# A change to a kernel

A Trainium2 kernel in raw Bass. Each change is traced through the code before it is run; then its result is given, and at the end why.

## The inputs

From the reference program:

~~~python
kernel_name = 'mk_flamingo_gated_d4_seqx_r8_6b99dd'
~~~

The reference program's inputs, by name, type and shape:

~~~text
x: float32 [8, 256, 128]
ctx_1024: float32 [8, 512, 128]
itok_BxS_8_8191: int32 [8, 256]
itok_BxS2_1_8191: int32 [8, 512]
mask_BxSxS2_if1: int32 [8, 256, 512]
mask_SxS2_bk0: bool [256, 512]
mask_BxS2_bk1: bool [8, 512]
g_xattn: float32 [4]
g_ffn: float32 [4]
L0_xattn_Wq: float32 [128, 128]
L0_xattn_bq: float32 [128]
L0_xattn_Wk: float32 [128, 128]
L0_xattn_bk: float32 [128]
L0_xattn_Wv: float32 [128, 128]
L0_xattn_bv: float32 [128]
L0_xattn_Wo: float32 [128, 128]
L0_xattn_bo: float32 [128]
L0_ffn_Wg: float32 [128, 8]
L0_ffn_W1: float32 [8, 128, 512]
L0_ffn_b1: float32 [8, 512]
L0_ffn_W2: float32 [8, 512, 128]
L0_ffn_b2: float32 [8, 128]
L1_xattn_w_query: float32 [128, 16, 64]
L1_xattn_b_query: float32 [16, 1, 64]
L1_xattn_w_value: float32 [128, 16, 64]
L1_xattn_b_value: float32 [16, 1, 64]
L1_xattn_w_key: float32 [128, 16, 64]
L1_xattn_b_key: float32 [16, 1, 64]
L1_xattn_w_projection: float32 [16, 128, 64]
L1_xattn_b_projection: float32 [1, 128]
L1_ffn_rhs: float32 [128, 128]
L2_xattn_W_q: float32 [128, 128]
L2_xattn_W_k: float32 [128, 128]
L2_xattn_W_v: float32 [128, 128]
L2_xattn_W_o: float32 [128, 128]
L2_ffn_router_W: float32 [128, 15]
L2_ffn_router_b: float32 [15]
L2_ffn_sW1: float32 [128, 128]
L2_ffn_sb1: float32 [128]
L2_ffn_sW2: float32 [128, 128]
L2_ffn_sb2: float32 [128]
L2_ffn_eW1: float32 [15, 128, 128]
L2_ffn_eb1: float32 [15, 128]
L2_ffn_eW2: float32 [15, 128, 128]
L2_ffn_eb2: float32 [15, 128]
L3_xattn_Wq: float32 [128, 128]
L3_xattn_bq: float32 [128]
L3_xattn_Wk: float32 [128, 128]
L3_xattn_bk: float32 [128]
L3_xattn_Wv: float32 [128, 128]
L3_xattn_bv: float32 [128]
L3_xattn_Wo: float32 [128, 128]
L3_xattn_bo: float32 [128]
L3_ffn_weight: float32 [128, 128]
L3_ffn_bias: float32 [128]
~~~

## The kernel

This version passes the check below. Parts that the changes do not touch are left out, as marked.

~~~python
from contextlib import ExitStack
import numpy as np
import concourse.bass as bass
from concourse import mybir
P = 128
B, S, S2, D = 8, 256, 512, 128
NTILE = B * S // P
QT = S // P
KT = S2 // P
CHUNK = 512
NCHUNK = B * S // CHUNK
HEADS = 16
BIG = 2.0 ** 100
# ... lines 14 to 16 left out
I32 = mybir.dt.int32
U8 = mybir.dt.uint8
# ... lines 19 to 22 left out
class Phase:
# ... lines 24 to 31 left out
    def sb(self, name, shape, dt=F32):
        return self.stack.enter_context(self.nc.sbuf_tensor(f"{self.name}_{name}", shape, dt))
    def ps(self, name, shape, dt=F32):
        return self.stack.enter_context(self.nc.psum_tensor(f"{self.name}_{name}", shape, dt))
    def sem(self, name):
        handle = self.nc.alloc_semaphore(f"{self.name}_{name}")
        Phase.used.append(handle)
        return handle
# ... lines 40 to 44 left out
    def block(self):
        return self.nc.Block(no_gpsimd_drain=True)
class Resident:
    pass
# ... lines 49 to 55 left out
            def _(sp):
                sp.dma_start(raw_gates[:, 0:4], io["g_xattn"].partition_broadcast(P)).then_inc(gates_in, 16)
                sp.dma_start(raw_gates[:, 4:8], io["g_ffn"].partition_broadcast(P)).then_inc(gates_in, 16)
                sp.dma_start(res.ident[:], io["c_ident"]).then_inc(loaded, 16)
                sp.dma_start(res.X[:], io["x"].rearrange("(t p) d -> p t d", p=P)).then_inc(loaded, 16)
                sp.wait_ge(loaded, 32)
            @block.scalar
            def _(act):
                act.wait_ge(gates_in, 32)
                act.activation(res.gates[:], raw_gates[:], ACT.Tanh).then_inc(gates_done, 1)
                act.wait_ge(gates_done, 1)
            @block.vector
            def _(dve):
                dve.memset(res.ones[:], 1.0).then_inc(ones_done, 1)
                dve.memset(res.onesb[:], 1.0).then_inc(ones_done, 1)
                dve.wait_ge(loaded, 32)
                dve.tensor_copy(res.identb[:], res.ident[:]).then_inc(cast_done, 1)
                dve.wait_ge(cast_done, 1)
                dve.wait_ge(ones_done, 2)
def norm_phase(nc, io, res, name, transposed=True):
    with Phase(nc, name) as ph:
# ... lines 77 to 86 left out
        xn_done, turned, copied = ph.sem("xn_done"), ph.sem("turned"), ph.sem("copied")
# ... lines 88 to 113 left out
            def _(act):
                act.wait_ge(var_done, 1)
                act.activation(std[:], var_eps[:], ACT.Sqrt).then_inc(std_done, 1)
                if transposed:
                    for c in range(NCHUNK):
                        act.wait_ge(turned, c + 1)
                        act.copy(res.xnT[:, c * CHUNK:(c + 1) * CHUNK], psT[c % 2][:]).then_inc(copied, 1)
                    act.wait_ge(copied, NCHUNK)
            @block.tensor
            def _(pe):
                if transposed:
                    for c in range(NCHUNK):
                        if c >= 2:
                            pe.wait_ge(copied, c - 1)
                        for k in range(4):
                            t = 4 * c + k
                            pe.wait_ge(xn_done, t + 1)
                            last = pe.transpose(psT[c % 2][:, k * P:(k + 1) * P], res.xn[:, t, :], res.ident[:])
                        last.then_inc(turned, 1)
def store_phase(nc, io, res):
    with Phase(nc, "store") as ph:
        stored = ph.sem("stored")
        with ph.block() as block:
            @block.sync
            def _(sp):
                sp.dma_start(io["out"].rearrange("(t p) d -> p t d", p=P), res.X[:]).then_inc(stored, 16)
                sp.wait_ge(stored, 16)
# ... lines 141 to 143 left out
def layer0_attention(nc, io, res):
    scale = 1.0 / float(np.sqrt(L0_E))
    with Phase(nc, "a0") as ph:
        Q = ph.sb("Q", [P, NTILE, D])
# ... lines 148 to 160 stand in the diff
        bkv = ph.sb("bkv", [P, 2, 2 * D])
        psQ = [ph.ps(f"psQ{i}", [P, CHUNK]) for i in range(2)]
        psKV = [ph.ps(f"psKV{i}", [P, 2, 2 * D]) for i in range(2)]
        w_in, ctx_in = ph.sem("w_in"), [ph.sem(f"ctx_in{i}") for i in range(4)]
        q_ready, kv_ready, q_out, kv_out = ph.sem("q_ready"), ph.sem("kv_ready"), ph.sem("q_out"), ph.sem("kv_out")
        n_w = 7
        with ph.block() as block:
            @block.sync
            def _(sp):
                sp.dma_start(wq[:], io["L0_WqT"]).then_inc(w_in, 16)
                sp.dma_start(wkv[:, 0:D], io["L0_WkT"]).then_inc(w_in, 16)
                sp.dma_start(wkv[:, D:2 * D], io["L0_WvT"]).then_inc(w_in, 16)
                sp.dma_start(bq[:], io["L0_bq"].partition_broadcast(P)).then_inc(w_in, 16)
                for j, name in enumerate(("L0_bk", "L0_bv")):
                    for two in range(2):
                        if j == 1 and two == 1:
                            continue
                        sp.dma_start(bkv[:, two, j * D:(j + 1) * D], io[name].partition_broadcast(P)).then_inc(w_in, 16)
                sp.dma_start(bkv[:, 1, D:2 * D], io["L0_bv"].partition_broadcast(P)).then_inc(ctx_in[0], 16)
# ... lines 180 to 182 left out
            def _(pe):
                pe.wait_ge(w_in, 16 * n_w)
                for t in range(NTILE):
                    if t % 4 == 0:
                        pe.wait_ge(ctx_in[t // 4], 32 if t == 0 else 16)
# ... lines 188 to 190 left out
                    pe.matmul(psQ[t % 2][:, 0:D], res.xnT[:, t * P:(t + 1) * P], wq[:], start=True, stop=True).then_inc(q_ready, 1)
                    for two in range(2):
                        last = pe.matmul(psKV[t % 2][:, two, :], ctxT[:, t, :, two], wkv[:], start=True, stop=True)
                    last.then_inc(kv_ready, 1)
            @block.vector
            def _(dve):
                dve.wait_ge(w_in, 16 * n_w)
                dve.wait_ge(ctx_in[0], 32)
                for t in range(NTILE):
                    dve.wait_ge(q_ready, t + 1)
                    dve.tensor_tensor(Q[:, t, :], psQ[t % 2][:, 0:D], bq[:], ALU.add).then_inc(q_out, 1)
# ... lines 202 to 208 stand in the diff
        m0 = [ph.sb(f"m0_{i}", full) for i in range(2)]
        sc = [ph.sb(f"sc_{i}", full) for i in range(2)]
        ex = [ph.sb(f"ex_{i}", full) for i in range(2)]
# ... lines 212 to 215 left out
        den = ph.sb("den", [P, rows])
        rec = ph.sb("rec", [P, rows])
        osum = ph.sb("osum", [P, 2, rows])
# ... lines 219 to 224 stand in the diff
        def kv_of(M, t, e):
            v = M[:, bass.ds(t, 1), :, :].rearrange("p o c (s h e) -> p e o h (c s)", h=L0_HEADS, e=L0_E)
            return v[:, e, :, :, :].to_broadcast(full)
        def flat(a):
            return a[:].rearrange("p l h s -> p (l h) s")
        with ph.block() as block:
            @block.gpsimd
            def _(pool):
                def products(t, b):
                    pool.tensor_tensor(m0[b][:], q_of(t, 0), kv_of(K, t, 0), ALU.mult).then_inc(m0_done, 1)
                def subtract(t, b):
                    pool.wait_ge(max_done, t + 1)
                    pool.tensor_tensor(flat(sc[b]), flat(sc[b]), mx[b][:].unsqueeze(2).to_broadcast([P, rows, L0_KEYS]),
                                       ALU.subtract).then_inc(sub_done, 1)
                def weighted(t, b):
                    pool.wait_ge(exp_done, t + 1)
                    pool.tensor_tensor(pv0[b][:], ex[b][:], kv_of(V, t, 0), ALU.mult).then_inc(pv0_done, 1)
# ... lines 242 to 249 left out
                subtract(0, 0)
                with pool.Fori(0, (NTILE - 2) // 2) as i:
                    for k in range(2):
# ... lines 253 to 264 stand in the diff
                    dve.tensor_tensor(m1[:], q_of(t, 1), kv_of(K, t, 1), ALU.mult).then_inc(m1_done, 1)
                    dve.wait_ge(m0_done, t + 1)
                    dve.wait_ge(m1_done, t + 1)
                    if not first:
                        dve.wait_ge(exp_done, t - 1)
                    dve.tensor_tensor(sc[b][:], m0[b][:], m1[:], ALU.add).then_inc(add_done, 1)
                    dve.wait_ge(add_done, t + 1)
                    dve.tensor_reduce(mx[b][:], flat(sc[b]), AX.X, ALU.max).then_inc(max_done, 1)
                def back(t, b):
                    dve.wait_ge(exp_done, t + 1)
                    dve.tensor_reduce(den[:], flat(ex[b]), AX.X, ALU.add).then_inc(den_done, 1)
                    dve.tensor_tensor(pv1[:], ex[b][:], kv_of(V, t, 1), ALU.mult).then_inc(pv1_done, 1)
# ... lines 277 to 296 left out
def project_out(nc, io, res, ph, O, wo_name, bo_name, gate):
    wo = ph.sb("wo", [P, D])
    bo = ph.sb("bo", [1, D])
    OT = [ph.sb(f"OT{i}", [P, CHUNK]) for i in range(2)]
    psT = [ph.ps(f"psT{i}", [P, CHUNK]) for i in range(2)]
    psY = [ph.ps(f"psY{i}", [P, CHUNK]) for i in range(2)]
    w_in, turned, copied, projected, added = (ph.sem(n) for n in ("w_in", "turned", "copied", "projected", "added"))
    with ph.block() as block:
        @block.sync
        def _(sp):
            sp.dma_start(wo[:], io[wo_name]).then_inc(w_in, 16)
            sp.dma_start(bo[:], io[bo_name].unsqueeze(0)).then_inc(w_in, 16)
# ... lines 309 to 330 left out
        def _(act):
            for c in range(NCHUNK):
                act.wait_ge(turned, c + 1)
                if c >= 2:
                    act.wait_ge(projected, c - 1)
                act.copy(OT[c % 2][:], psT[c % 2][:]).then_inc(copied, 1)
        @block.vector
        def _(dve):
            for c in range(NCHUNK):
                dve.wait_ge(projected, c + 1)
                x = res.X[:, 4 * c:4 * c + 4, :].rearrange("p t d -> p (t d)")
                dve.scalar_tensor_tensor(x, psY[c % 2][:], gate, x, ALU.mult, ALU.add).then_inc(added, 1)
            dve.wait_ge(added, NCHUNK)
def experts(nc, io, res, name, E, H, act_fn, weights, biases, out_bias, combine, gate_done=None):
# ... lines 345 to 347 left out
    with Phase(nc, name) as ph:
# ... lines 349 to 355 left out
        psY = [ph.ps(f"psY{i}", [P, 4, D]) for i in range(2)]
        w_in = [ph.sem(f"w_in{i}") for i in range(2)]
# ... lines 358 to 360 left out
        with ph.block() as block:
            @block.sync
            def _(sp):
                def load(e, b):
                    ds = bass.ds(e, 1)
# ... lines 366 to 456 left out
def route(nc, io, res, name, E, top_k, w_name, b_name, finish):
    EP = max(E, 8)
    with Phase(nc, name) as ph:
# ... lines 460 to 471 left out
        w_in, logits, biased, topped, shifted, exped, summed, inverted, normed = (
            ph.sem(n) for n in ("w_in", "logits", "biased", "topped", "shifted", "exped", "summed", "inverted", "normed"))
# ... lines 474 to 477 left out
            def _(sp):
                sp.dma_start(wg[:], io[w_name]).then_inc(w_in, 16)
                sp.dma_start(iota[:], io["c_iota"][0:E].partition_broadcast(P)).then_inc(w_in, 16)
                if b_name:
                    sp.dma_start(bg[:], io[b_name].partition_broadcast(P)).then_inc(w_in, 16)
            @block.tensor
            def _(pe):
                pe.wait_ge(w_in, 48 if b_name else 32)
                for t in range(NTILE):
                    last = pe.matmul(psL[:, t, :], res.xnT[:, t * P:(t + 1) * P], wg[:], start=True, stop=True)
                last.then_inc(logits, 1)
            @block.scalar
            def _(act):
                act.wait_ge(shifted, 1)
                act.activation(prob[:], prob[:], ACT.Exp).then_inc(exped, 1)
# ... lines 493 to 524 left out
def layer0_experts(nc, io, res):
    E, H, capacity = 8, 512, 256
    wide = [P, NTILE, E]
    with Phase(nc, "f0") as outer:
        combine = outer.sb("combine", [P, E, NTILE])
        def keep_by_capacity(ph, prob, val, onehot):
            tri = ph.sb("tri", [P, P])
# ... lines 532 to 535 left out
            first = ph.sb("first", [P, E])
# ... lines 537 to 542 left out
                def _(sp):
                    sp.dma_start(tri[:], io["c_tri"]).then_inc(tri_in, 16)
                @block.tensor
                def _(pe):
                    pe.wait_ge(tri_in, 16)
                    for k in range(2):
                        pe.matmul(psC[k][:], tri[:], onehot[:, k], start=True, stop=False, skip_group_check=True)
                        for t in range(NTILE - 1):
                            last = pe.matmul(psC[k][:, t + 1:, :], res.ones[:], onehot[:, k, t:t + 1, :].to_broadcast([P, NTILE - 1 - t, E]),
                                             start=False, stop=(t == NTILE - 2), skip_group_check=True)
                        last.then_inc(counted, 1)
                    for t in range(NTILE):
                        last = pe.matmul(psT[:], res.ones[:], onehot[:, 0, t, :], start=(t == 0), stop=(t == NTILE - 1))
                    last.then_inc(counted, 1)
# ... lines 557 to 584 left out
def layer2_experts(nc, io, res):
    E, top_k = 15, 3
    with Phase(nc, "f2") as outer:
        combine = outer.sb("combine", [P, E + 1, NTILE])
        def chosen(ph, prob, val, onehot):
            mask = ph.sb("mask", [P, NTILE, E])
            step = ph.sem("step")
            with ph.block() as block:
                @block.vector
                def _(dve):
                    dve.tensor_copy(combine[:, 0, :], res.gates[:, 6:7].to_broadcast([P, NTILE])).then_inc(step, 1)
                    dve.tensor_tensor(mask[:], onehot[:, 0], onehot[:, 1], ALU.add).then_inc(step, 1)
                    dve.wait_ge(step, 2)
                    dve.tensor_tensor(mask[:], mask[:], onehot[:, 2], ALU.add).then_inc(step, 1)
                    dve.wait_ge(step, 3)
                    dve.scalar_tensor_tensor(combine[:, 1:, :].rearrange("p e t -> p t e"), mask[:], res.gates[:, 6:7], prob[:],
                                             ALU.mult, ALU.mult).then_inc(step, 1)
                    dve.wait_ge(step, 4)
        route(nc, io, res, "f2r", E, top_k, "L2_router_W", "L2_router_b", chosen)
        experts(nc, io, res, "f2e", E + 1, D, ACT.Relu, (io["L2_W1"], io["L2_W2"]), io["L2_b1"], io["L2_b2"], combine)
HEAD_E = D // HEADS
PAIRS = HEADS // 2
PAIR_ROWS = 2 * HEAD_E
COMBOS = ((0, 0), (0, 1), (0, 2), (1, 0), (1, 1), (2, 0))
COMBO_ROWS = len(COMBOS) * PAIR_ROWS
RING = 3
V_COLS = 32
SLOT = HEAD_E + 1
QUAD = 4
# ... lines 614 to 697 stand in the diff
                    dve.tensor_tensor(rest[:], y[n % 2][:], p0, ALU.subtract).then_inc(split, 1)
                    dve.wait_ge(split, 4 * n + 2)
# ... lines 700 to 705 stand in the diff
                    dve.wait_ge(pos_split, 1)
                    dve.tensor_copy(p0, posf[:]).then_inc(pos_split, 1)
                    dve.wait_ge(pos_split, 2)
                    dve.tensor_tensor(posr[:], posf[:], p0, ALU.subtract).then_inc(pos_split, 1)
                    dve.wait_ge(pos_split, 3)
# ... lines 711 to 749 stand in the diff
        max_rest = ph.sb("max_rest", [HALF * QT, P])
        max_parts = [ph.sb(f"max_parts{i}", [HALF * QT, 3, P], BF16) for i in range(2)]
        probs = [ph.sb(f"probs{i}", [P, KT, S]) for i in range(2 * QUAD)]
        OT = ph.sb("OT", [P, 2, S])
        den, rec = ph.sb("den", [P, 4, 4, 2]), ph.sb("rec", [P, 4, 4, 2])
        A = ph.sb("A", [P, QT, D])
        AT = ph.sb("AT", [P, S])
        junk = [ph.sb(f"junk{i}", [P, S2], BF16) for i in range(2)]
        carrier = [ph.sb(f"carrier{i}", [P, 1]) for i in range(2)]
        if cfg.slopes:
# ... lines 760 to 816 stand in the diff
        max_scored, max_read = ph.sem("max_scored"), ph.sem("max_read")
        max_turned, max_split = ph.sem("max_turned"), ph.sem("max_split")
        max_in = [ph.sem(f"max_in{i}") for i in range(2)]
# ... lines 820 to 822 left out
        back_turned, back_copied, projected, added = (ph.sem(n) for n in ("back_turned", "back_copied", "projected", "added"))
# ... lines 824 to 833 left out
        with ph.block() as block:
# ... lines 835 to 1035 left out
            def _(dve):
# ... lines 1037 to 1058 left out
                def split_max(v, half):
                    done = (2 * v + half) * n_split
                    dve.wait_ge(max_turned, 2 * v + half + 1)
                    m, parts = psX[0:HALF * QT, 0:P], max_parts[half]
# ... lines 1063 to 1090 left out
                normalise(B - 1)
                add(B - 1)
                dve.wait_ge(added, B)
WIDE_E = 64
# ... lines 1095 to 1154 stand in the diff
        q_b = [ph.sb(f"q_b{i}", [P, S], BF16) for i in range(4)]
        values = [ph.sb(f"values{i}", [P, KT, WIDE_V]) for i in range(RING)]
        max_row = [ph.sb(f"max_row{i}", [P, HEADS * S], BF16) for i in range(RING)]
        mx = [ph.sb(f"mx{i}", [P, HEADS * QT]) for i in range(RING)]
        max_b = ph.sb("max_b", [HEADS * QT, P], BF16)
        probs = [ph.sb(f"probs{i}", [P, KT, S]) for i in range(4)]
        half_sum = [ph.sb(f"half_sum{i}", [P, 2, S]) for i in range(2)]
        key_sum = [ph.sb(f"key_sum{i}", [P, S]) for i in range(4)]
        rec = ph.sb("rec", [P, S])
        OT = ph.sb("OT", [P, W_PAIRS, S])
# ... lines 1165 to 1168 left out
        psY = ph.ps("psY", [P, CHUNK])
# ... lines 1170 to 1179 left out
        projected, added = ph.sem("projected"), ph.sem("added")
# ... lines 1181 to 1190 left out
        with ph.block() as block:
# ... lines 1192 to 1212 left out
            def _(pool):
                for r in range(RING):
                    pool.memset(max_row[r][:], 0.0).then_inc(zeroed, 1)
                def heads(w, first):
# ... lines 1217 to 1396 left out
def layer1_int8(nc, io, res):
    with Phase(nc, "q1") as ph:
# ... lines 1399 to 1401 left out
        wq = ph.sb("wq", [P, D], BF16)
# ... lines 1403 to 1410 left out
        psY = [ph.ps(f"psY{i}", [P, 4, D]) for i in range(2)]
        w_in, step, w_turned, w_copied = (ph.sem(n) for n in ("w_in", "step", "w_turned", "w_copied"))
        rounded, turned, copied, made, scaled, added = (ph.sem(n) for n in ("rounded", "turned", "copied", "made", "scaled", "added"))
        with ph.block() as block:
            @block.sync
            def _(sp):
                sp.dma_start(wT[:], io["L1_rhsT"]).then_inc(w_in, 16)
# ... lines 1418 to 1480 left out
            def _(act):
                for c in range(NCHUNK):
                    act.wait_ge(turned, c + 1)
                    act.copy(xq[:, c * CHUNK:(c + 1) * CHUNK], psT[c % 2][:]).then_inc(copied, 1)
def layer3_ternary(nc, io, res):
    with Phase(nc, "q3") as ph:
# ... lines 1487 to 1491 left out
        wq = ph.sb("wq", [P, D], BF16)
        bias = ph.sb("bias", [P, D])
# ... lines 1494 to 1499 left out
        psY = [ph.ps(f"psY{i}", [P, 4, D]) for i in range(2)]
        w_in, step, x_reduced, x_turned, x_topped, w_reduced, w_summed = (
            ph.sem(n) for n in ("w_in", "step", "x_reduced", "x_turned", "x_topped", "w_reduced", "w_summed"))
        rounded, ternary, turned, copied, made, scaled, added = (
# ... lines 1504 to 1506 left out
            def _(sp):
                sp.dma_start(w[:], io["L3_wT"]).then_inc(w_in, 16)
                sp.dma_start(bias[:], io["L3_bias"].partition_broadcast(P)).then_inc(w_in, 16)
# ... lines 1510 to 1568 left out
            def _(act):
                for c in range(NCHUNK):
                    act.wait_ge(turned, c + 1)
                    act.copy(xq[:, c * CHUNK:(c + 1) * CHUNK], psT[c % 2][:]).then_inc(copied, 1)
def more_layouts(a, io):
# ... lines 1574 to 1594 left out
    for part in range(3):
# ... lines 1596 to 1603 left out
    io["L1_bv"] = a["L1_xattn_b_value"].reshape(W_PAIRS, P).T
    io["L1_bp"] = a["L1_xattn_b_projection"]
def build(nc, io, stop=99, start=0):
    res = Resident()
    with Phase(nc, "res") as ph:
        res.X = ph.sb("X", [P, NTILE, D])
        res.xn = ph.sb("xn", [P, NTILE, D])
        res.xnT = ph.sb("xnT", [P, NTILE * P])
        res.gates = ph.sb("gates", [P, 8])
        res.ident = ph.sb("ident", [P, P])
# ... lines 1614 to 1619 stand in the diff
            lambda: (norm_phase(nc, io, res, "n1"), layer0_experts(nc, io, res)),
            lambda: (norm_phase(nc, io, res, "n2"), layer1_attention(nc, io, res)),
            lambda: (norm_phase(nc, io, res, "n3", transposed=False), layer1_int8(nc, io, res)),
# ... lines 1623 to 1635 left out
    io = {
        "x": a["x"].reshape(B * S, D),
        "ctxT": np.ascontiguousarray(a["ctx_1024"].reshape(B * S2, D).T),
        "g_xattn": a["g_xattn"], "g_ffn": a["g_ffn"],
        "c_ident": np.eye(P, dtype=np.float32),
    }
# ... lines 1642 to 1656 left out
    io = {n: nc.dram_tensor(f"in_{n}", v.shape, mybir.dt.from_np(v.dtype), kind="ExternalInput").ap() for n, v in arrays.items()}
# ... lines 1658 to 1661 left out
~~~

## The check

Each version is built for the chip and then run in the instruction-level simulator with its race detector on. The run must end, and the outputs must be finite and agree with the reference within bounds. A version can fail by a data race, a semaphore race, a deadlock, NaN or inf, wrong values, a read of memory that it has not written, or a refusal by the build. The simulator fills memory that was never written with NaN and refuses most reads of bytes that still belong to an earlier tile.

## Change 1, to the kernel above

~~~diff
--- before.py
+++ after.py
@@ -148,13 +148,13 @@
         K = ph.sb("K", [P, NTILE, 2, D])
         V = ph.sb("V", [P, NTILE, 2, D])
         O = ph.sb("O", [P, NTILE, D])
-        project_qkv_layer0(nc, io, res, Q, K, V)
-        attend_layer0(nc, Q, K, V, O, scale)
+        ctxT = ph.sb("ctxT", [P, NTILE, P, 2])
+        project_qkv_layer0(nc, io, res, Q, K, V, ctxT)
+        attend_layer0(nc, io, res, Q, K, V, O, ctxT, scale)
         with Phase(nc, "a0o") as po:
             project_out(nc, io, res, po, O, "L0_WoT", "L0_bo", res.gates[:, 0:1])
-def project_qkv_layer0(nc, io, res, Q, K, V):
+def project_qkv_layer0(nc, io, res, Q, K, V, ctxT):
     with Phase(nc, "a0p") as ph:
-        ctxT = ph.sb("ctxT", [P, NTILE, P, 2])
         wq = ph.sb("wq", [P, D])
         wkv = ph.sb("wkv", [P, 2 * D])
         bq = ph.sb("bq", [P, D])
@@ -202,7 +202,9 @@
                     dve.wait_ge(kv_ready, t + 1)
                     dve.tensor_tensor(K[:, t], psKV[t % 2][:, :, 0:D], bkv[:, :, 0:D], ALU.add).then_inc(kv_out, 1)
                     dve.tensor_tensor(V[:, t], psKV[t % 2][:, :, D:2 * D], bkv[:, :, D:2 * D], ALU.add).then_inc(kv_out, 1)
-def attend_layer0(nc, Q, K, V, O, scale):
+def attend_layer0(nc, io, res, Q, K, V, O, ctxT, scale):
+    n_chunks = B * S2 // CHUNK
+    fold_scale = 1.0 / float(np.sqrt(WIDE_E))
     full = [P, L0_GROUPS, L0_HEADS, L0_KEYS]
     rows = L0_GROUPS * L0_HEADS
     with Phase(nc, "a0a") as ph:
@@ -219,6 +221,21 @@
         m0_done, m1_done, add_done, max_done = (ph.sem(n) for n in ("m0_done", "m1_done", "add_done", "max_done"))
         sub_done, exp_done, pv0_done, pv1_done = (ph.sem(n) for n in ("sub_done", "exp_done", "pv0_done", "pv1_done"))
         den_done, rec_done, osum_done, norm_done = (ph.sem(n) for n in ("den_done", "rec_done", "osum_done", "norm_done"))
+        w1q, w1k = ph.sb("w1q", [WIDE_E, HEADS, D]), ph.sb("w1k", [WIDE_E, HEADS, D])
+        b1q, b1v, b1p = ph.sb("b1q", [WIDE_E, HEADS]), ph.sb("b1v", [P, W_PAIRS]), ph.sb("b1p", [1, D])
+        wk = [ph.sb(f"wk{i}", [P, D]) for i in range(2)]
+        bk = ph.sb("bk", [1, D])
+        minus_i = ph.sb("minus_i", [P, P], BF16)
+        parts = [ph.sb(f"parts{i}", [P, 3, CHUNK], BF16) for i in range(2)]
+        psG = [ph.ps(f"psG{i}", [P, 4, D]) for i in range(2)]
+        psB = ph.ps("psB", [P, HEADS])
+        psR = ph.ps("psR", [1, D])
+        psK = [ph.ps(f"psK{i}", [P, CHUNK]) for i in range(2)]
+        w_in, folded, fold_copied = ph.sem("w_in"), ph.sem("folded"), ph.sem("fold_copied")
+        minus_done = ph.sem("minus_done")
+        k_made, k_cut = [ph.sem(f"k_made{i}") for i in range(2)], [ph.sem(f"k_cut{i}") for i in range(2)]
+        k_stored = [ph.sem(f"k_stored{i}") for i in range(2)]
+        n_w = 10
         def q_of(t, e):
             v = Q[:, bass.ds(t, 1), :].rearrange("p o (l h e) -> p (o l) h e", h=L0_HEADS, e=L0_E)
             return v[:, :, :, e:e + 1].to_broadcast(full)
@@ -253,12 +270,86 @@
                         step(2 * i + 1 + k, (1 + k) % 2)
                 step(NTILE - 1, 1, last=True)
                 weighted(NTILE - 1, 1)
+            @block.sync
+            def _(sp):
+                sp.dma_start(w1q[:], io["L1_wq"].rearrange("n e d -> e n d")).then_inc(w_in, 16)
+                sp.dma_start(w1k[:], io["L1_wk"].rearrange("n e d -> e n d")).then_inc(w_in, 16)
+                sp.dma_start(b1q[:], io["L1_bq"]).then_inc(w_in, 16)
+                sp.dma_start(b1v[:], io["L1_bv"]).then_inc(w_in, 16)
+                sp.dma_start(b1p[:], io["L1_bp"]).then_inc(w_in, 16)
+                sp.dma_start(res.wv1[:], io["L1_wv"]).then_inc(w_in, 16)
+                sp.dma_start(res.wo1[:], io["L1_wo"].rearrange("(c p) d -> p c d", p=P)).then_inc(w_in, 16)
+                sp.dma_start(wk[0][:], io["L2_WkT"]).then_inc(w_in, 16)
+                sp.dma_start(wk[1][:], io["L3_WkT"]).then_inc(w_in, 16)
+                sp.dma_start(bk[:], io["L3_bk"].unsqueeze(0)).then_inc(w_in, 16)
+                sp.wait_ge(w_in, 16 * n_w)
+                with sp.Fori(0, n_chunks) as n:
+                    for l in range(2):
+                        sp.wait_ge(k_cut[l], 3 * n + 3)
+                        sp.dma_start(res.keys[l][bass.ds(n, 1)].rearrange("o c f k -> f (o c) k"), parts[l][:]).then_inc(k_stored[l], 16)
+                for l in range(2):
+                    sp.wait_ge(k_stored[l], 16 * n_chunks)
+            @block.tensor
+            def _(pe):
+                def chunk(n, first):
+                    keys = ctxT[:, bass.ds(2 * n, 2)].rearrange("d t n c -> d (t n c)")
+                    for l in range(2):
+                        if not first:
+                            pe.wait_ge(k_cut[l], 3 * n)
+                        last = pe.matmul(psK[l][:], wk[l][:], keys, start=True, stop=False, skip_group_check=True)
+                        if l == 1:
+                            last = pe.matmul(psK[l][:], bk[:], res.ones[0:1, :].unsqueeze(1).to_broadcast([1, CHUNK // P, P]),
+                                             start=False, stop=False, skip_group_check=True)
+                        last.then_inc(k_made[l], 1)
+                    for part in range(2):
+                        for l in range(2):
+                            pe.wait_ge(k_cut[l], 3 * n + part + 1)
+                            pe.matmul(psK[l][:], minus_i[:], parts[l][:, part, :], start=False, stop=(part == 1), skip_group_check=True).then_inc(k_made[l], 1)
+                pe.wait_ge(w_in, 16 * n_w)
+                for n in range(HEADS):
+                    if n % 4 == 0 and n >= 8:
+                        pe.wait_ge(fold_copied, n // 4 - 1)
+                    last = pe.matmul(psG[n // 4 % 2][:, n % 4, :], w1q[:, n, :], w1k[:, n, :], start=True, stop=True)
+                    if n % 4 == 3:
+                        last.then_inc(folded, 1)
+                for n in range(HEADS):
+                    pe.matmul(psB[:, n:n + 1], w1k[:, n, :], b1q[:, n:n + 1], start=True, stop=True)
+                for p in range(W_PAIRS):
+                    pe.matmul(psR[:], b1v[:, p:p + 1], res.wo1[:, p, :], start=(p == 0), stop=False)
+                pe.matmul(psR[:], res.ones[0:1, 0:1], b1p[:], start=False, stop=True).then_inc(folded, 1)
+                pe.wait_ge(minus_done, 1)
+                chunk(0, True)
+                with pe.Fori(1, n_chunks) as n:
+                    chunk(n, False)
             @block.scalar
             def _(act):
-                with act.Fori(0, NTILE // 2) as i:
-                    for b in range(2):
-                        act.wait_ge(sub_done, 2 * i + b + 1)
-                        act.activation(ex[b][:], sc[b][:], ACT.Exp, scale=scale).then_inc(exp_done, 1)
+                def exponential(t, b):
+                    act.wait_ge(sub_done, t + 1)
+                    act.activation(ex[b][:], sc[b][:], ACT.Exp, scale=scale).then_inc(exp_done, 1)
+                def cut(n, part, first):
+                    for l in range(2):
+                        if part == 0 and not first:
+                            act.wait_ge(k_stored[l], 16 * n)
+                        act.wait_ge(k_made[l], 3 * n + part + 1)
+                        act.copy(parts[l][:, part, :], psK[l][:]).then_inc(k_cut[l], 1)
+                act.activation(minus_i[:], res.ident[:], ACT.Identity, scale=-1.0).then_inc(minus_done, 1)
+                exponential(0, 0)
+                for c in range(HEADS // 4):
+                    act.wait_ge(folded, c + 1)
+                    act.activation(res.G[:, 4 * c:4 * c + 4, :], psG[c % 2][:], ACT.Identity, scale=fold_scale).then_inc(fold_copied, 1)
+                act.wait_ge(folded, HEADS // 4 + 1)
+                act.activation(res.q_bias[:], psB[:], ACT.Identity, scale=fold_scale).then_inc(fold_copied, 1)
+                act.copy(res.bias_row1[:], psR[:]).then_inc(fold_copied, 1)
+                exponential(1, 1)
+                for part in range(3):
+                    cut(0, part, True)
+                with act.Fori(1, n_chunks) as i:
+                    exponential(2 * i, 0)
+                    cut(i, 0, False)
+                    cut(i, 1, False)
+                    exponential(2 * i + 1, 1)
+                    cut(i, 2, False)
+                act.wait_ge(fold_copied, HEADS // 4 + 2)
             @block.vector
             def _(dve):
                 def front(t, b, first=False):
@@ -614,84 +705,110 @@
 QUADS = HEADS // QUAD
 HALF = HEADS // 2
 class LayerTwo:
-    name, weights, q_bias = "a2", "L2", False
+    name, weights, keys, q_bias = "a2", "L2", 0, False
     scale = 1.0 / float(np.sqrt(HEAD_E))
     gate, sink, slopes = 2, 1.0, True
 class LayerThree:
-    name, weights, q_bias = "a3", "L3", True
+    name, weights, keys, q_bias = "a3", "L3", 1, True
     scale = float(D) ** -0.5
     gate, sink, slopes = 3, 0.0, False
-def split_and_store(nc, io, res, cfg, qs, ks, ps_scr, bias_row, wo):
-    n_q, n_k = NCHUNK, B * S2 // CHUNK
+def prepare(nc, io, res, cfg, qs, pos_scr, k_op, q_op, values, consts):
+    wo, wv, bias_row = consts.wo, consts.wv, consts.bias_row
     with Phase(nc, cfg.name + "p") as ph:
-        wq, wk = ph.sb("wq", [P, D]), ph.sb("wk", [P, D])
-        bq, bk, bv = ph.sb("bq", [P, 1]), ph.sb("bk", [P, 1]), ph.sb("bv", [P, 1])
-        bqs = ph.sb("bqs", [P, 1])
-        bo = ph.sb("bo", [1, D])
-        ctx = [ph.sb(f"ctx{i}", [P, CHUNK]) for i in range(2)]
+        wq = ph.sb("wq", [P, D])
+        bq, bv, bqs, bo = ph.sb("bq", [P, 1]), ph.sb("bv", [P, 1]), ph.sb("bqs", [P, 1]), ph.sb("bo", [1, D])
         y = [ph.sb(f"y{i}", [P, CHUNK]) for i in range(2)]
         rest = ph.sb("rest", [P, CHUNK])
         parts = [ph.sb(f"parts{i}", [P, 3, CHUNK], BF16) for i in range(2)]
-        pos = ph.sb("pos", [B, S2], I32)
-        posf, posr = ph.sb("posf", [B, S2]), ph.sb("posr", [B, S2])
-        pos_parts = ph.sb("pos_parts", [B, 3, S2], BF16)
+        if cfg.slopes:
+            pos = ph.sb("pos", [B, S2], I32)
+            posf, posr = ph.sb("posf", [B, S2]), ph.sb("posr", [B, S2])
+            pos_parts = ph.sb("pos_parts", [B, 3, S2], BF16)
+            slopes, slopes_b = ph.sb("slopes", [9, HEADS, S]), ph.sb("slopes_b", [9, HEADS, S], BF16)
+        else:
+            tri_i, triT_i, padT_i = ph.sb("tri_i", [P, QT, S2], U8), ph.sb("triT_i", [P, KT, S], U8), ph.sb("padT_i", [P, B, KT], U8)
+            pad_i = ph.sb("pad_i", [P, B, S2], U8)
         psY = [ph.ps(f"psY{i}", [P, CHUNK]) for i in range(2)]
         psB = ph.ps("psB", [1, D])
-        w_in, ctx_in, projected, biased = ph.sem("w_in"), [ph.sem(f"ctx_in{i}") for i in range(2)], ph.sem("projected"), ph.sem("biased")
+        w_in, const_in, projected, biased = ph.sem("w_in"), ph.sem("const_in"), ph.sem("projected"), ph.sem("biased")
         split, pos_split, bias_made, bias_scaled = ph.sem("split"), ph.sem("pos_split"), ph.sem("bias_made"), ph.sem("bias_scaled")
-        stored, row_done = [ph.sem(f"stored{i}") for i in range(2)], ph.sem("row_done")
-        n_w = 3 + 4 * cfg.q_bias + cfg.slopes
+        stored, pos_stored, row_done = [ph.sem(f"stored{i}") for i in range(2)], ph.sem("pos_stored"), ph.sem("row_done")
+        cleared, ones_set, slopes_cut, slopes_in, masks_made = (
+            ph.sem(n) for n in ("cleared", "ones_set", "slopes_cut", "slopes_in", "masks_made"))
+        n_w = 3 + 3 * cfg.q_bias
+        n_const = 2 if cfg.slopes else 4
         w = cfg.weights
         with ph.block() as block:
             @block.sync
             def _(sp):
                 sp.dma_start(wq[:], io[w + "_WqT"]).then_inc(w_in, 16)
-                sp.dma_start(wk[:], io[w + "_WkT"]).then_inc(w_in, 16)
                 sp.dma_start(wo[:], io[w + "_WoT"]).then_inc(w_in, 16)
+                sp.dma_start(wv[:], io[w + "_WvT"]).then_inc(w_in, 16)
                 if cfg.q_bias:
-                    for t, b in ((bq, "_bq"), (bk, "_bk"), (bv, "_bv")):
+                    for t, b in ((bq, "_bq"), (bv, "_bv")):
                         sp.dma_start(t[:], io[w + b].unsqueeze(1)).then_inc(w_in, 16)
                     sp.dma_start(bo[:], io[w + "_bo"].unsqueeze(0)).then_inc(w_in, 16)
                 if cfg.slopes:
-                    sp.dma_start(pos[:], io["key_pos"]).then_inc(w_in, 16)
-                for n in range(n_k):
-                    if n >= 2:
-                        sp.wait_ge(projected, n_q + n - 1)
-                    sp.dma_start(ctx[n % 2][:], io["ctxT"][:, n * CHUNK:(n + 1) * CHUNK]).then_inc(ctx_in[n % 2], 16)
+                    sp.dma_start(pos[:], io["key_pos"]).then_inc(const_in, 16)
+                    sp.dma_start(slopes[:], io["c_slopes"]).then_inc(const_in, 16)
+                else:
+                    sp.dma_start(tri_i[:], io["tri"].rearrange("(t p) k -> p t k", p=P)).then_inc(const_in, 16)
+                    sp.dma_start(triT_i[:], io["triT"].rearrange("(t p) q -> p t q", p=P)).then_inc(const_in, 16)
+                    sp.dma_start(padT_i[:], io["padT"]).then_inc(const_in, 16)
+                    sp.dma_start(pad_i[:].rearrange("p b k -> p (b k)"), io["pad"].partition_broadcast(P)).then_inc(const_in, 16)
+                for n in range(NCHUNK):
+                    sp.wait_ge(split, 4 * n + 4)
+                    for b in range(2):
+                        sp.dma_start(qs[2 * n + b].rearrange("c f q -> f c q"), parts[n % 2][:, :, b * S:(b + 1) * S]).then_inc(stored[n % 2], 16)
+                if cfg.slopes:
+                    sp.wait_ge(pos_split, 5)
+                    sp.dma_start(pos_scr, pos_parts[:]).then_inc(pos_stored, 16)
+                    sp.wait_ge(slopes_cut, 1)
+                    sp.wait_ge(cleared, 3 * RING)
+                    for r in range(RING):
+                        sp.dma_start(q_op[r][COMBO_ROWS:COMBO_ROWS + 9], slopes_b[:]).then_inc(slopes_in, 16)
+                    sp.wait_ge(pos_stored, 16)
+                    sp.wait_ge(slopes_in, 16 * RING)
+                for i in range(2):
+                    sp.wait_ge(stored[i], 16 * NCHUNK)
             @block.tensor
             def _(pe):
                 pe.wait_ge(w_in, 16 * n_w)
-                for n in range(n_q + n_k):
+                for n in range(NCHUNK):
                     if n >= 2:
                         pe.wait_ge(biased, n - 1)
-                    if n < n_q:
-                        pe.matmul(psY[n % 2][:], wq[:], res.xnT[:, n * CHUNK:(n + 1) * CHUNK], start=True, stop=True).then_inc(projected, 1)
-                    else:
-                        m = n - n_q
-                        pe.wait_ge(ctx_in[m % 2], 16 * (m // 2 + 1))
-                        pe.matmul(psY[n % 2][:], wk[:], ctx[m % 2][:], start=True, stop=True).then_inc(projected, 1)
+                    pe.matmul(psY[n % 2][:], wq[:], res.xnT[:, n * CHUNK:(n + 1) * CHUNK], start=True, stop=True).then_inc(projected, 1)
                 if cfg.q_bias:
                     pe.matmul(psB[:], bv[:], wo[:], start=True, stop=True).then_inc(bias_made, 1)
             @block.scalar
             def _(act):
                 if cfg.q_bias:
                     act.wait_ge(bias_scaled, 1)
-                for n in range(n_q + n_k):
+                for n in range(NCHUNK):
                     act.wait_ge(projected, n + 1)
                     if n >= 2:
                         act.wait_ge(split, 4 * (n - 1))
-                    is_q = n < n_q
-                    bias = (bqs if is_q else bk)[:] if cfg.q_bias else 0.0
-                    act.activation(y[n % 2][:], psY[n % 2][:], ACT.Identity, bias=bias, scale=cfg.scale if is_q else 1.0).then_inc(biased, 1)
+                    act.activation(y[n % 2][:], psY[n % 2][:], ACT.Identity, bias=bqs[:] if cfg.q_bias else 0.0, scale=cfg.scale).then_inc(biased, 1)
+                act.wait_ge(const_in, 16 * n_const)
+                if cfg.slopes:
+                    act.copy(slopes_b[:], slopes[:]).then_inc(slopes_cut, 1)
+                else:
+                    act.copy(consts.pad[:], pad_i[:]).then_inc(masks_made, 1)
+                    act.copy(consts.padT[:], padT_i[:]).then_inc(masks_made, 1)
+                    act.wait_ge(masks_made, 2)
             @block.vector
             def _(dve):
                 dve.wait_ge(w_in, 16 * n_w)
                 if cfg.q_bias:
                     dve.tensor_scalar(bqs[:], bq[:], cfg.scale, None, ALU.mult).then_inc(bias_scaled, 1)
-                for n in range(n_q + n_k):
+                for r in range(RING):
+                    dve.memset(q_op[r][:], 0.0).then_inc(cleared, 1)
+                    dve.memset(k_op[r][:], 1.0).then_inc(cleared, 1)
+                    dve.memset(values[r][:], 0.0).then_inc(cleared, 1)
+                for n in range(NCHUNK):
                     dve.wait_ge(biased, n + 1)
                     if n >= 2:
-                        dve.wait_ge(stored[n % 2], 32 * (n // 2) if n - 2 < n_q else 32 * (n_q // 2) + 16 * ((n - n_q) // 2))
+                        dve.wait_ge(stored[n % 2], 32 * (n // 2))
                     p0, p1, p2 = (parts[n % 2][:, k, :] for k in range(3))
                     dve.tensor_copy(p0, y[n % 2][:]).then_inc(split, 1)
                     dve.wait_ge(split, 4 * n + 1)
@@ -700,6 +817,7 @@
                     dve.tensor_copy(p1, rest[:]).then_inc(split, 1)
                     dve.wait_ge(split, 4 * n + 3)
                     dve.tensor_tensor(p2, rest[:], p1, ALU.subtract).then_inc(split, 1)
+                dve.wait_ge(const_in, 16 * n_const)
                 if cfg.slopes:
                     p0, p1, p2 = (pos_parts[:, k, :] for k in range(3))
                     dve.tensor_copy(posf[:], pos[:]).then_inc(pos_split, 1)
@@ -711,39 +829,38 @@
                     dve.tensor_copy(p1, posr[:]).then_inc(pos_split, 1)
                     dve.wait_ge(pos_split, 4)
                     dve.tensor_tensor(p2, posr[:], p1, ALU.subtract).then_inc(pos_split, 1)
+                else:
+                    dve.tensor_scalar(consts.tri[:], tri_i[:], BIG, None, ALU.mult).then_inc(masks_made, 1)
+                    dve.tensor_scalar(consts.triT[:], triT_i[:], BIG, None, ALU.mult).then_inc(masks_made, 1)
+                dve.wait_ge(cleared, 3 * RING)
+                for r in range(RING):
+                    for s in range(2):
+                        heads = values[r][:].rearrange("p k (g s j) m -> p (k g) s j m", g=2, s=2)[:, :, s, :, s * SLOT + HEAD_E]
+                        dve.memset(heads, 1.0).then_inc(ones_set, 1)
                 if cfg.q_bias:
                     dve.wait_ge(bias_made, 1)
                     dve.tensor_tensor(bias_row[:], psB[:], bo[:], ALU.add).then_inc(row_done, 1)
                     dve.wait_ge(row_done, 1)
-            @block.gpsimd
-            def _(pool):
-                for n in range(n_q + n_k):
-                    pool.wait_ge(split, 4 * n + 4)
-                    if n < n_q:
-                        for b in range(2):
-                            pool.dma_start(qs[2 * n + b].rearrange("c f q -> f c q"), parts[n % 2][:, :, b * S:(b + 1) * S]).then_inc(stored[n % 2], 16)
-                    else:
-                        pool.dma_start(ks[n - n_q].rearrange("c f k -> f c k"), parts[n % 2][:]).then_inc(stored[n % 2], 16)
-                n_stored = 32 * (n_q // 2) + 16 * (n_k // 2)
-                if cfg.slopes:
-                    pool.wait_ge(pos_split, 5)
-                    pool.dma_start(ps_scr, pos_parts[:]).then_inc(stored[0], 16)
-                pool.wait_ge(stored[0], n_stored + 16 * cfg.slopes)
-                pool.wait_ge(stored[1], n_stored)
+                dve.wait_ge(ones_set, 2 * RING)
+                if not cfg.slopes:
+                    dve.wait_ge(masks_made, 4)
 def narrow_attention(nc, io, res, cfg):
     rows = COMBO_ROWS + (9 if cfg.slopes else 0)
     with Phase(nc, cfg.name) as ph:
         qs = nc.dram_tensor(cfg.name + "_qs", [B, 3, D, S], BF16).ap()
-        ks = nc.dram_tensor(cfg.name + "_ks", [B, 3, D, S2], BF16).ap()
+        ks = res.keys[cfg.keys]
         pos_scr = nc.dram_tensor(cfg.name + "_pos", [B, 3, S2], BF16).ap()
-        wo = ph.sb("wo", [P, D])
-        wv = ph.sb("wv", [P, D])
-        bias_row = ph.sb("bias_row", [1, D])
-        split_and_store(nc, io, res, cfg, qs, ks, pos_scr, bias_row, wo)
+        consts = Resident()
+        wo, wv, bias_row = consts.wo, consts.wv, consts.bias_row = ph.sb("wo", [P, D]), ph.sb("wv", [P, D]), ph.sb("bias_row", [1, D])
+        if not cfg.slopes:
+            tri, triT = consts.tri, consts.triT = ph.sb("tri", [P, QT, S2], BF16), ph.sb("triT", [P, KT, S], BF16)
+            padT = consts.padT = ph.sb("padT", [P, B, KT])
+            pad = consts.pad = ph.sb("pad", [P, B, S2], BF16)
         k_op = [ph.sb(f"k_op{i}", [P, PAIRS, S2], BF16) for i in range(RING)]
         q_op = [ph.sb(f"q_op{i}", [P, HEADS, S], BF16) for i in range(RING)]
         cT = [ph.sb(f"cT{i}", [P, S2]) for i in range(RING)]
         values = [ph.sb(f"values{i}", [P, KT, HEADS, V_COLS]) for i in range(RING)]
+        prepare(nc, io, res, cfg, qs, pos_scr, k_op, q_op, values, consts)
         madd = [ph.sb(f"madd{i}", [P, QT, S2], BF16) for i in range(RING)]
         maddT = [ph.sb(f"maddT{i}", [P, KT, S], BF16) for i in range(RING)]
         mx = [ph.sb(f"mx{i}", [P, HEADS * QT]) for i in range(RING)]
@@ -760,57 +877,11 @@
             mask_i = [ph.sb(f"mask{i}", [P, QT, S2], I32) for i in range(RING)]
             maskT_i = [ph.sb(f"maskT{i}", [P, KT, S], I32) for i in range(RING)]
         else:
-            tri, triT = ph.sb("tri", [P, QT, S2], BF16), ph.sb("triT", [P, KT, S], BF16)
-            padT = ph.sb("padT", [P, B, KT])
             padT_now = [ph.sb(f"padT_now{i}", [P, KT]) for i in range(RING)]
-            pad = ph.sb("pad", [P, B, S2], BF16)
         psM = [ph.ps(f"psM{i}", [P, S2]) for i in range(2)]
         psE = [ph.ps(f"psE{i}", [P, KT, S]) for i in range(2)]
         psO = ph.ps("psO", [P, 2, S])
         psX = ph.ps("psX", [P, CHUNK])
-        with Phase(nc, cfg.name + "c") as pc:
-            const_in, const_done, static_done = pc.sem("const_in"), pc.sem("const_done"), pc.sem("static_done")
-            if cfg.slopes:
-                slopes = pc.sb("slopes", [P, HEADS, S])
-            else:
-                tri_i, triT_i, padT_i = pc.sb("tri_i", [P, QT, S2], U8), pc.sb("triT_i", [P, KT, S], U8), pc.sb("padT_i", [P, B, KT], U8)
-                pad_i = pc.sb("pad_i", [P, B, S2], U8)
-            with pc.block() as block:
-                @block.sync
-                def _(sp):
-                    sp.dma_start(wv[:], io[cfg.weights + "_WvT"]).then_inc(const_in, 16)
-                    if cfg.slopes:
-                        sp.dma_start(slopes[COMBO_ROWS:COMBO_ROWS + 9], io["c_slopes"]).then_inc(const_in, 16)
-                    else:
-                        sp.dma_start(tri_i[:], io["tri"].rearrange("(t p) k -> p t k", p=P)).then_inc(const_in, 16)
-                        sp.dma_start(triT_i[:], io["triT"].rearrange("(t p) q -> p t q", p=P)).then_inc(const_in, 16)
-                        sp.dma_start(padT_i[:], io["padT"]).then_inc(const_in, 16)
-                        sp.dma_start(pad_i[:].rearrange("p b k -> p (b k)"), io["pad"].partition_broadcast(P)).then_inc(const_in, 16)
-                    sp.wait_ge(const_in, 32 if cfg.slopes else 80)
-                @block.gpsimd
-                def _(pool):
-                    for r in range(RING):
-                        pool.memset(k_op[r][:], 1.0).then_inc(static_done, 1)
-                        pool.memset(values[r][:], 0.0).then_inc(static_done, 1)
-                @block.vector
-                def _(dve):
-                    for r in range(RING):
-                        dve.memset(q_op[r][:], 0.0).then_inc(const_done, 1)
-                    dve.wait_ge(const_in, 32 if cfg.slopes else 80)
-                    dve.wait_ge(const_done, RING)
-                    dve.wait_ge(static_done, 2 * RING)
-                    for r in range(RING):
-                        if cfg.slopes:
-                            dve.tensor_copy(q_op[r][COMBO_ROWS:COMBO_ROWS + 9], slopes[COMBO_ROWS:COMBO_ROWS + 9]).then_inc(const_done, 1)
-                        for s in range(2):
-                            heads = values[r][:].rearrange("p k (g s j) m -> p (k g) s j m", g=2, s=2)[:, :, s, :, s * SLOT + HEAD_E]
-                            dve.memset(heads, 1.0).then_inc(const_done, 1)
-                    if not cfg.slopes:
-                        dve.tensor_scalar(tri[:], tri_i[:], BIG, None, ALU.mult).then_inc(const_done, 1)
-                        dve.tensor_scalar(triT[:], triT_i[:], BIG, None, ALU.mult).then_inc(const_done, 1)
-                        dve.tensor_copy(padT[:], padT_i[:]).then_inc(const_done, 1)
-                        dve.tensor_copy(pad[:], pad_i[:]).then_inc(const_done, 1)
-                    dve.wait_ge(const_done, 4 * RING if cfg.slopes else 3 * RING + 4)
         n_loads = 2 * len(COMBOS) + len(COMBOS) + 1 + (3 + 2 if cfg.slopes else 0)
         loaded = [ph.sem(f"loaded{i}") for i in range(RING)]
         masked = ph.sem("masked")
@@ -1095,60 +1166,11 @@
 WIDE_V = HEADS * WIDE_E
 W_PAIRS = HEADS // 2
 VC = WIDE_V // CHUNK
-def fold_weights(nc, io, res, G, q_bias, wv, wo, bias_row):
-    scale = 1.0 / 8.0
-    with Phase(nc, "a1p") as ph:
-        wq, wk = ph.sb("wq", [WIDE_E, HEADS, D]), ph.sb("wk", [WIDE_E, HEADS, D])
-        bq = ph.sb("bq", [WIDE_E, HEADS])
-        bv = ph.sb("bv", [P, W_PAIRS])
-        bp = ph.sb("bp", [1, D])
-        psG = [ph.ps(f"psG{i}", [P, 4, D]) for i in range(2)]
-        psB = ph.ps("psB", [P, HEADS])
-        psR = ph.ps("psR", [1, D])
-        w_in, folded, copied, bias_made, bias_done = (ph.sem(n) for n in ("w_in", "folded", "copied", "bias_made", "bias_done"))
-        with ph.block() as block:
-            @block.sync
-            def _(sp):
-                sp.dma_start(wq[:], io["L1_wq"].rearrange("n e d -> e n d")).then_inc(w_in, 16)
-                sp.dma_start(wk[:], io["L1_wk"].rearrange("n e d -> e n d")).then_inc(w_in, 16)
-                sp.dma_start(bq[:], io["L1_bq"]).then_inc(w_in, 16)
-                sp.dma_start(bv[:], io["L1_bv"]).then_inc(w_in, 16)
-                sp.dma_start(bp[:], io["L1_bp"]).then_inc(w_in, 16)
-                sp.dma_start(wv[:], io["L1_wv"]).then_inc(w_in, 16)
-                sp.dma_start(wo[:], io["L1_wo"].rearrange("(c p) d -> p c d", p=P)).then_inc(w_in, 16)
-            @block.tensor
-            def _(pe):
-                pe.wait_ge(w_in, 16 * 7)
-                for n in range(HEADS):
-                    if n % 4 == 0 and n >= 8:
-                        pe.wait_ge(copied, n // 4 - 1)
-                    last = pe.matmul(psG[n // 4 % 2][:, n % 4, :], wq[:, n, :], wk[:, n, :], start=True, stop=True)
-                    if n % 4 == 3:
-                        last.then_inc(folded, 1)
-                for n in range(HEADS):
-                    pe.matmul(psB[:, n:n + 1], wk[:, n, :], bq[:, n:n + 1], start=True, stop=True)
-                for p in range(W_PAIRS):
-                    last = pe.matmul(psR[:], bv[:, p:p + 1], wo[:, p, :], start=(p == 0), stop=(p == W_PAIRS - 1))
-                last.then_inc(bias_made, 1)
-            @block.vector
-            def _(dve):
-                for c in range(HEADS // 4):
-                    dve.wait_ge(folded, c + 1)
-                    dve.tensor_scalar(G[:, 4 * c:4 * c + 4, :], psG[c % 2][:], scale, None, ALU.mult).then_inc(copied, 1)
-                dve.wait_ge(bias_made, 1)
-                dve.tensor_scalar(q_bias[:], psB[:], scale, None, ALU.mult).then_inc(bias_done, 1)
-                dve.tensor_tensor(bias_row[:], psR[:], bp[:], ALU.add).then_inc(bias_done, 1)
-                dve.wait_ge(bias_done, 2)
 def layer1_attention(nc, io, res):
     halves = 2
     with Phase(nc, "a1") as ph:
         max_scr = nc.dram_tensor("a1_max", [RING, HEADS * QT, P], BF16).ap()
-        G = ph.sb("G", [P, HEADS, D])
-        q_bias = ph.sb("q_bias", [P, HEADS])
-        wv = ph.sb("wv", [P, WIDE_V])
-        wo = ph.sb("wo", [P, W_PAIRS, D])
-        bias_row = ph.sb("bias_row", [1, D])
-        fold_weights(nc, io, res, G, q_bias, wv, wo, bias_row)
+        G, q_bias, wv, wo, bias_row = res.G, res.q_bias, res.wv1, res.wo1, res.bias_row1
         cT = [ph.sb(f"cT{i}", [P, S2]) for i in range(RING)]
         cTb = [ph.sb(f"cTb{i}", [P, S2], BF16) for i in range(RING)]
         q_op = [ph.sb(f"q_op{i}", [P, HEADS, S]) for i in range(RING)]
@@ -1614,6 +1636,12 @@
         res.identb = ph.sb("identb", [P, P], BF16)
         res.ones = ph.sb("ones", [P, P])
         res.onesb = ph.sb("onesb", [P, P], BF16)
+        res.G = ph.sb("G", [P, HEADS, D])
+        res.q_bias = ph.sb("q_bias", [P, HEADS])
+        res.wv1 = ph.sb("wv1", [P, WIDE_V])
+        res.wo1 = ph.sb("wo1", [P, W_PAIRS, D])
+        res.bias_row1 = ph.sb("bias_row1", [1, D])
+        res.keys = [nc.dram_tensor(f"keys{i}", [B, 3, D, S2], BF16).ap() for i in (2, 3)]
         load_phase(nc, io, res)
         steps = [
             lambda: (norm_phase(nc, io, res, "n0"), layer0_attention(nc, io, res)),
~~~

### Trace

1. The diff, hunk by hunk.
 - `layer0_attention`: `ctxT` [P,16,P,2] moves from phase a0p to a0, so it outlives the projection.
 - `attend_layer0`: new SBUF (`w1q`, `w1k`, `b1q`, `b1v`, `b1p`, `wk`, `bk`, `minus_i`, `parts`), PSUM (`psG` x2, `psB`, `psR`, `psK` x2) and semaphores (`w_in`, `folded`, `fold_copied`, `minus_done`, `k_made`, `k_cut`, `k_stored`). A sync and a tensor stream are added, and the scalar stream is rewritten.
 - `split_and_store` becomes `prepare`: key projection removed, query stores moved to sync, constants folded in, new semaphores `const_in`, `pos_stored`, `cleared`, `ones_set`, `slopes_cut`, `slopes_in`, `masks_made`.
 - `narrow_attention`: `ks = res.keys[cfg.keys]`; mask tiles allocated earlier; the constant phase removed.
 - `fold_weights` removed; `layer1_attention` takes `res.G` and its companions.
 - `build`: five resident tiles and two DRAM key tensors.

2. Space. The new resident tiles take 8192+64+4096+4096+512 = 16960 bytes per partition. The printed residents take 26144, giving 43104. Does the main phase of `narrow_attention` with slopes still fit? `wo`, `wv`, `bias_row` 1536; `k_op` 24576; `q_op` 24576; `cT` 6144; `values` 24576; `madd` and `maddT` 12288; `mx` 384; maxima 2048; `probs` 32768; `OT` 2048; `den`, `rec` 256; `A`, `AT` 2048; `junk` 2048; `carrier` 8; int32 masks 24576. That is 159880, or 202984 with the residents. About 208 KiB (212992) is usable, so it fits. In a0a the size of `full` depends on left-out `L0_` constants, so no total can be formed.

3. PSUM. a0a's printed tiles take six banks: `psG` 2, `psB` 1, `psR` 1, `psK` 2. `prepare` needs three, and `psM` and the others are allocated after it returns. No printed total exceeds eight.

4. Key chunks in a0a, with `n_chunks` = 8. Chunk 0: PE writes `psK[l]` and raises `k_made[l]` to 1. ACT waits `3*n+part+1` = 1, copies to part 0, and `k_cut[l]` becomes 1. PE waits for 1, subtracts, `k_made` = 2; then cut 2, made 3, cut 3. Chunk 4 begins behind `k_cut >= 12`, and chunk 7 ends at 24. Can PE overwrite `psK` while ACT reads it? `pe.wait_ge(k_cut[l], 3 * n)` covers the next chunk, and `3 * n + part + 1` covers the subtractions. Every PE/ACT access to each bank is ordered.

5. Can ACT overwrite `parts` that the store or PE still reads? The store of chunk n starts after `3 * n + 3`, and part 0 of chunk n+1 waits `k_stored[l] >= 16*(n+1)`. Parts 1 and 2 follow on the ACT queue. PE's read of parts 0 and 1 ended before `k_made` reached 3n+3, which ACT waited on. One store per semaphore is in flight, so DMA partial increments cannot mix.

6. Accumulation in `psK`. The start matmul clears its bank's bits and the later ones add. The PSUM page of the Trainium skill allows a synchronised read in the middle of a group. `minus_i` is minus the identity, so each pass leaves the remainder. For `l == 1` the rank-one matmul adds `bk` to all 512 columns before the first cut. `keys` flattens t, n, c into columns 512n to 512n+511, the same order the removed chunk loads used. The values agree. The rhs is [1,4,128] against a flat [P,512] output; the element counts match, and any shape check is not printed.

7. Folding. `psG` slot 0 is reused at n=8 behind `fold_copied >= 1`, slot 1 at n=12 behind 2. `folded` reaches 4, then 5 after the last `psR` matmul. Matmuls complete in program order, as the TensorE page states, so 5 also covers `psB`. `fold_copied` ends at 4+2 = 6, and ACT waits for `HEADS // 4 + 2` = 6. `w_in` receives ten DMAs and is waited only at 160.

8. Exponentials. Tiles 0 and 1 are outside the loop, and i = 1..7 gives 2..15 with slots 0 and 1. Can the interleaving deadlock? `cut(i,0)` needs the store of chunk i-1, which needs only cuts already queued earlier on ACT. PE waits for no later exponential, and the exponentials, fed by Pool and DVE, need nothing from PE or the stores. There is no cycle.

9. `prepare`, both variants. `n_w` is 3 for layer 2 and 6 for layer 3, matching the DMAs. `const_in` is 2 or 4 DMAs, waited at the total. For chunk 2 DVE waits `stored[0] >= 32`, exactly chunk 0's two stores; chunk 2's stores come later behind `split >= 12`. The final 16*4 = 64 per parity matches four stores.

10. Slopes. Can the `q_op` DMA race the zero memset? Sync waits `cleared >= 9`, the full count, and `slopes_cut >= 1` for its source. Rows 96:105 have nine partitions at both ends. The ones in `values` are set by DVE after the same full `cleared` count. These close.

11. Layer 3 takes the other arm. ACT runs
 `act.copy(consts.pad[:], pad_i[:]).then_inc(masks_made, 1)`
 `act.copy(consts.padT[:], padT_i[:]).then_inc(masks_made, 1)`
 `act.wait_ge(masks_made, 2)`
 DVE runs two `tensor_scalar` instructions for `consts.tri` and `consts.triT`, each with `.then_inc(masks_made, 1)`, and finally `dve.wait_ge(masks_made, 4)`. There are four increments in all, two from each engine. Which two meet ACT's wait for 2?

12. Is DVE held behind ACT's copies? After its last split, DVE waits only `const_in >= 64`, as ACT does; the two are then free. ACT's last activation precedes DVE's last splits, but nothing orders ACT's pad copies with the DVE multiplies. Two DVE increments, one of each, or two ACT increments can satisfy `masks_made >= 2`. The wait cannot prove that ACT's own copies are complete, since a queue's issue order is not completion. DVE's wait for 4 is the full total and is sound; ACT's partial wait is not.

13. Does another line remove the ambiguity? `cleared`, `ones_set` and `pos_split` are DVE only, and `slopes_cut` is ACT only. `masks_made` alone has two producers with a partial threshold, and no wait lies between them. The DVE wait for 4 does cover the data before DVE leaves the block, so values need not be wrong; the fault is in the semaphore.

14. Remaining places. `res.G`, `res.q_bias` and `res.bias_row1` are written by ACT and waited; `wv1` and `wo1` are covered by `w_in`; both key tensors are fully waited by sync. Every moved read has a writer.

15. Weighing. The riskiest data paths, `psK` and `parts`, close through `k_cut`, `k_made` and `k_stored`. The one fault found is `act.wait_ge(masks_made, 2)`, which unordered ACT and DVE increments can both meet, on every run of layer 3. The space of a0a and the flat-against-3-D matmul shape stay unseen and rank lower. The forecast is a semaphore race on `masks_made`.

Verdict before the run: it fails with a semaphore race (chance of passing: 17 in 100).

### Result

The version failed with a semaphore race.

~~~text
SemaphoreRace: DVE (I-13075) increments semaphore 157:a3p_masks_made from 2 to 3 and is not ordered after Activation (I-13091)'s wait for it >= 2, which can be met by Activation (I-13024) (incremented it to 1), Activation (I-13025) (incremented it to 2) and also by Activation (I-13024) (incremented it to 1) and this update: on hardware the wait may pass after either.
~~~

## Trying a fix

Steps 11 to 13 found it: I-13091 is `act.wait_ge(masks_made, 2)`, I-13024 and I-13025 are ACT's pad copies, and I-13075 is a DVE mask multiply that can replace the second copy. Waiting for all four increments in ACT, as DVE already does, leaves no substitute.

~~~diff
--- before.py
+++ after.py
@@ -796,5 +796,5 @@
                     act.copy(consts.pad[:], pad_i[:]).then_inc(masks_made, 1)
                     act.copy(consts.padT[:], padT_i[:]).then_inc(masks_made, 1)
-                    act.wait_ge(masks_made, 2)
+                    act.wait_ge(masks_made, 4)
             @block.vector
             def _(dve):
~~~

The two ACT copies and two DVE multiplies make exactly 4, so both waits count every increment and none is left over. Each engine queues its own increments before its wait, and `prepare` lets neither multiply depend on ACT's wait, so no cycle arises. Space is unchanged. The a3p semaphore was reached after the earlier phases; the remaining risk is a wrong value or a second race in layer 3 that this message hid. Chance of passing: 86 in 100.

The patched version passed the check.

The run confirms that a wait for all four increments removes the race and hides no second fault that the check can find; the patched version was not run on a chip. It cures the fault. It gives up ACT reaching the block's end before DVE's two mask multiplies are done, an order that the pad copies do not need. A semaphore for ACT's copies alone, with DVE's wait lowered to 2, would keep the engines apart.

## Why change 1 failed

The rule behind the message: a wait for at least a count must not be reachable through different sets of increments, unless the one left out is ordered after the wait or after the increments that it counted. Before the change DVE made all four constants and counted them on `const_done`, waited at its full total, while Pool's memsets had `static_done` to themselves.

Harm on a chip looks unlikely (not run). DVE's wait for 4 already covered all four writes before DVE left the block. The block's end appears to join the engines: in `norm_phase` ACT alone waits for the last `copied`, and the next phase's PE reads `res.xnT` with no wait for it. An early ACT exit would then expose no unfinished mask, though the join itself is not printed.

The trace in hindsight. The cause was reached. Steps 11 and 12 decided it, and both hold. Recounted: 16960 bytes of new residents, 43104 in all, 159880 for the slopes phase, 202984 together; `n_w` 3 and 6; `stored` 64 per parity; `k_cut` 24.

Step 13's remark that DVE's wait for 4 covers the data fits the message, which reports only a semaphore. The patched version leaves the a0a code untouched and passes, which settles the doubts over its space and the flat-against-3-D matmul operand. Step 6's comparison of `ctxT` order with the old loads rested on left-out load lines; the pass bears it out. Step 15 named no second fault, and none showed.

To carry over. When two engines share a completion semaphore, as when work formerly on one is split over both, add up every increment and check each wait below the total: unless the increments that it leaves out are ordered after it, or after those that it counted, wait for the full total or give each engine its own semaphore.
